# A change to a kernel

A Trainium2 kernel in raw Bass. Each change is traced through the code before it is run; then its result is given, and at the end why.

## The inputs

From the reference program:

~~~python
kernel_name = 'mk_flamingo_gated_d4_seqx_r8_5a9088'
~~~

The reference program's inputs, by name, type and shape:

~~~text
x: float32 [4, 512, 128]
ctx_1024: float32 [4, 77, 128]
mask_Bx1x1xS2_bk0: bool [4, 1, 1, 77]
mask_BxSxS2_bf0: bool [4, 512, 77]
g_xattn: float32 [4]
g_ffn: float32 [4]
L0_xattn_Wq: float32 [128, 128]
L0_xattn_bq: float32 [128]
L0_xattn_Wk: float32 [128, 128]
L0_xattn_bk: float32 [128]
L0_xattn_Wv: float32 [128, 128]
L0_xattn_bv: float32 [128]
L0_xattn_Wo: float32 [128, 128]
L0_xattn_bo: float32 [128]
L0_ffn_w1s: float32 [128, 512]
L0_ffn_w2s: float32 [128, 512]
L0_ffn_w3s: float32 [512, 128]
L0_ffn_W1: float32 [8, 128, 512]
L0_ffn_W2: float32 [8, 128, 512]
L0_ffn_W3: float32 [8, 512, 128]
L0_ffn_Wg: float32 [128, 8]
L1_xattn_Wq: float32 [128, 128]
L1_xattn_Wk: float32 [128, 128]
L1_xattn_Wv: float32 [128, 128]
L1_xattn_Wo: float32 [128, 128]
L1_xattn_rel_bias: float32 [16, 32]
L1_ffn_router_DE: float32 [128, 8]
L1_ffn_w1_eDF: float32 [8, 128, 352]
L1_ffn_w3_eDF: float32 [8, 128, 352]
L1_ffn_w2_eFD: float32 [8, 352, 128]
L1_ffn_ws1_DF: float32 [128, 352]
L1_ffn_ws3_DF: float32 [128, 352]
L1_ffn_ws2_FD: float32 [352, 128]
L2_xattn_wQ_w: float32 [1024, 128]
L2_xattn_wQ_b: float32 [1024]
L2_xattn_wK_w: float32 [1024, 128]
L2_xattn_wK_b: float32 [1024]
L2_xattn_wV_w: float32 [1024, 128]
L2_xattn_wV_b: float32 [1024]
L2_xattn_wOut_w: float32 [128, 1024]
L2_xattn_wOut_b: float32 [128]
L2_ffn_W_exp: float32 [128, 512]
L2_ffn_b_exp: float32 [512]
L2_ffn_up_weights: float32 [9, 256, 2, 2]
L2_ffn_up_bias: float32 [512]
L2_ffn_down_weights: float32 [9, 256, 2, 2]
L2_ffn_W_con: float32 [512, 128]
L2_ffn_b_con: float32 [128]
L2_ffn_down_bias: float32 [128]
L3_xattn_Wq: float32 [128, 128]
L3_xattn_Wkv: float32 [256, 128]
L3_xattn_Wout: float32 [128, 128]
L3_ffn_router_w: float32 [128, 16]
L3_ffn_gate_w: float32 [16, 128, 128]
L3_ffn_up_w: float32 [16, 128, 128]
L3_ffn_down_w: float32 [16, 128, 128]
~~~

## The kernel

This version passes the check below. Parts that the changes do not touch are left out, as marked.

~~~python
import numpy as np
import concourse.bass as bass
from concourse import mybir
from contextlib import ExitStack
P = 128
B, S, SK, D = 4, 512, 77, 128
TOKENS = B * S
TILES = TOKENS // P
QT = S // P
GROUPS = TILES // 4
BK = B * SK
HG = 8
# ... lines 13 to 22 left out
ROUTED_TILES = {l: CHOICES[l] * n for l, n in CHOICE_TILES.items()}
# ... lines 24 to 68 left out
def flamingo_kernel(nc, d, out):
# ... lines 70 to 73 left out
    with ctx:
# ... lines 75 to 84 left out
        keys = sb("keys", B * 16 * SK)
# ... lines 86 to 153 left out
        expert_f = sb("expert_f", ROUTED_TILES[3])
        expert_of = sb("expert_of", ROUTED_TILES[0], i32)
# ... lines 156 to 166 left out
        s = {n: sem(n) for n in (
# ... lines 168 to 171 left out
            "outT_psum", "outT_sbuf", "proj_psum", "x_new", "stats_done", "mask2_copied", "dve_chain", "pool_chain",
            "logits_psum", "rank_psum", "hots_ready", "pos_ready", "weights_ready", "scattered", "scattered_second", "up_psum",
            "act_ready", "hid_ready", "y_psum", "y_taken", "bfly_loaded", "stored",
# ... lines 175 to 177 left out
            "combined", "layer_rstd", "keys_set_v", "keys_set_a", "fold_taken", "half_heads_set", "down_moved", "router_in", "nmr_ready", "xn2_ready", "rT_psum", "rT_sbuf", "gated", "experts_ready")}
# ... lines 179 to 194 left out
            eng.drain().then_inc(s["phase_done"], 1)
            eng.wait_ge(s["phase_done"], ENGINES * no)
        def ends(no):
            return barriers[no] > (barriers[no - 1] if no else 0)
        ATT = {l: dict(layer=l, units=1 if l == 3 else 2) for l in range(4)}
        FFN = {0: dict(E=8, F=HID, act=ACT.Gelu), 1: dict(E=8, F=352, act=ACT.Silu),
               2: dict(E=0, F=HID, act=ACT.Gelu), 3: dict(E=16, F=128, act=ACT.Silu)}
        STREAMED = (0, 1, 3)
        phases, barriers = [], []
        for l in range(4):
            if l < 3:
                phases.append(("keys", l, 0))
            phases.append(("attention", l, 0))
            if l < 2:
                phases += [("shared", l, 0), ("routed", l, 0), ("shared", l, 1)]
            else:
                phases.append(("router", l, 0))
# ... lines 212 to 218 stand in the diff
        def group_range(kind, part):
            if kind == "dense":
                return range(GROUPS)
            return range(0, GROUPS - 1) if part == 0 else range(GROUPS - 1, GROUPS)
        def chunks(F):
            return [(c, min(P, F - c)) for c in range(0, F, P)]
        totals, at = {k: 0 for k in s}, []
        totals |= {f"{name}{k}": 0 for name in ("xin_pairs", "y_pairs") for k in range(2)}
        for kind, l, part in phases:
            at.append(dict(totals))
            if kind == "attention":
                units = TILES * ATT[l]["units"]
                for k in ("xn_ready", "xnT_psum", "xnT_sbuf"):
                    totals[k] += TILES
                if l != 2:
                    for k in ("qT_psum", "qT_sbuf", "out_psum", "out_inverted", "out_scaled", "outT_psum", "outT_sbuf"):
                        totals[k] += TILES
                for k in ("proj_psum", "x_new"):
# ... lines 237 to 255 left out
            if kind == "router" and l == 2:
# ... lines 257 to 259 left out
            if (kind == "shared" and part == 0) or (kind == "router" and l == 3):
# ... lines 261 to 263 left out
            if kind in ("shared", "dense"):
                groups = len(group_range(kind, part))
                jobs = groups * len(chunks(FFN[l]["F"]))
                for k in ("up_psum", "hid_ready") + (("act_ready",) if kind != "dense" else ()):
                    totals[k] += jobs
                for k in ("y_psum", "x_new"):
                    totals[k] += groups
            if kind == "keys" and l != 3:
                totals["mean_var_done"] += 1 if l == 0 else 2
            if kind == "dense":
# ... lines 274 to 276 left out
            if kind == "routed":
                n = ROUTED_TILES[l] // UNIT[l]
                for k in ("xnT_psum", "xnT_sbuf", "weights_ready", "up_psum", "act_ready", "hid_ready", "y_psum", "y_taken"):
# ... lines 280 to 291 left out
        xn_of = {l: xn_all[:, :] for l in range(3)} | {3: keys[:, 2464:2464 + TILES * D]}
        LAG = {0: 4, 1: 4, 3: 5}
        hidT_of = {0: keys[:, 0:4096], 1: keys[:, 0:4096], 2: region_c[:, 0:4096]}
# ... lines 295 to 363 left out
            1: [(ctxT[:, :], d["ctxT"])],
            2: [(wk[:, :], d["L3_xattn_WkT"]), (wv[:, :], d["L3_xattn_WvT"]), (wks[:, :], d["L3_xattn_WkT_swapped"])],
            3: []}
        router_loads = {0: [(router_w[:, 0:8], d["L0_ffn_Wg"])] + tables(8), 1: [(router_w[:, 0:8], d["L1_ffn_router_DE"])],
                        3: [(router_w[:, :], d["L3_ffn_router_w"])] + tables(16)}
        ROUTER_IN = {0: 16 * len(router_loads[0]), 1: 16 * (len(router_loads[0]) + len(router_loads[1])),
                     3: 16 * sum(len(v) for v in router_loads.values())}
        late_loads = {
            0: [(wq[:, :], d["L1_xattn_WqT"]), (wo[:, :], d["L1_xattn_WoT"])],
            1: [(wkT2, d["L2_xattn_WkT"]), (wvT2, d["L2_xattn_WvT"]),
                (dense_bias[0], rows("L2_ffn_b_con").to_broadcast([P, D])), (dense_bias[1], rows("L2_ffn_down_bias").to_broadcast([P, D])),
                (wq2.rearrange("p (c e) -> p c e", e=D), d["L2_xattn_wQ_w"].rearrange("(c p) e -> p c e", p=P)),
                (woT2.rearrange("p (c e) -> p c e", e=D), d["L2_xattn_WoT"].rearrange("(c p) e -> p c e", p=P))],
            2: [(wq[:, :], d["L3_xattn_WqT"]), (wo[:, :], d["L3_xattn_WoT"]), (wqs[:, :], d["L3_xattn_WqT_swapped"])],
            3: []}
        next_experts = {
            0: expert_loads(1, ("L1_ffn_ws1_DF", "L1_ffn_ws3_DF", "L1_ffn_ws2_FD"),
# ... lines 381 to 386 stand in the diff
        RELOADED_KEYS_3 = RELOADED_3 - 16 * len(late_loads[2])
        RELOADED_2 = 16 * sum(len(early_loads[l]) + len(late_loads[l]) for l in range(2))
        K_BANK = {0: 0, 1: 6, 3: 2}
        VJ = B
        KV = {0: dict(kv_psum=0), 1: dict(kv_psum=1 + VJ), 2: dict(kv_psum=2 * (1 + VJ)), 3: dict(kv_psum=2 * (1 + VJ) + 48)}
        HOTS = {0: 0, 1: 1, 3: 2}
        RANKS = HALF * 16
        def ranks_at(h, c):
            at = (6, 152) if h == 0 else (1 + c, 0)
            return bank(at[0], at[1], at[1] + RANKS)
        def totals_at(h, c):
            at = (6, 152 + RANKS + 16 * c) if h == 0 else (1 + c, RANKS)
            return bank(at[0], at[1], at[1] + 16)
        V_TAKEN = {0: 0, 1: VJ, 3: 2 * VJ}
        REPEATED = {0: 0, 1: 1, 3: 2}
        down_T = region_a[:, 0:HID]
        down_result = keys[:, 4096:4096 + HID]
        block = ctx.enter_context(nc.Block())
        def experts_of(eng, l, t):
            E, U = FFN[l]["E"], UNIT[l]
            word = eng.value_load(expert_of[0:1, ds(t, 1)], min_val=0, max_val=E ** U - 1)
# ... lines 408 to 413 left out
        def _(sp):
# ... lines 415 to 424 left out
            for no, (kind, l, sub) in enumerate(phases):
                z = at[no]
                if kind == "keys" and l == 0:
# ... lines 428 to 438 left out
                if kind == "attention":
# ... lines 440 to 455 left out
                if kind == "router" or (kind == "shared" and sub == 0):
# ... lines 457 to 469 left out
                if (kind == "shared" and sub == 1) or kind == "dense":
                    sp.wait_ge(s["reloaded"], 16 * reloads)
                if kind == "keys" and l == 1:
# ... lines 473 to 478 left out
                if kind == "keys" and l == 2:
# ... lines 480 to 491 left out
                if kind == "routed":
# ... lines 493 to 504 left out
                    def store(t, k):
                        sp.wait_ge(s["y_taken"], z["y_taken"] + t + 1)
# ... lines 507 to 531 left out
                    phase_end(sp, barriers[no])
            sp.wait_ge(s["stored"], 16 * GROUPS)
        def scores(k):
            two = psum[:, 2 * k * BANK:(2 * k + 2) * BANK].rearrange("p (a c) -> p a c", a=2)
            return two[:, :, 0:UW // 2].rearrange("p a (h k) -> p a h k", k=SK)
        def by_head(ap):
            return ap.rearrange("p (a h k) -> p a h k", a=2, k=SK)
        def over_keys(ap):
            return ap.rearrange("p (a h o) -> p a h o", a=2, o=1).to_broadcast([P, 2, HG // 2, SK])
        HD = {0: 8, 1: 8, 3: 16}
        TRANSPOSED = 4 * BANK
        OUT, MIX = 6, 7
        @block.tensor
        def _(pe):
            mm, tr = nc.tensor.matmul, nc.tensor.transpose
            def keys_phase(l, z, before):
                if l == 2:
# ... lines 549 to 554 stand in the diff
                pe.wait_ge(s["repeated"], REPEATED[l] + 1)
                for b in range(B):
                    if b >= 2:
                        pe.wait_ge(s["v_taken"], V_TAKEN[l] + b - 1)
                    if l == 1 and b == 1:
                        pe.wait_ge(s["x_new"], before["x_new"])
                    for c in range(NC):
                        o = 2 * BANK + (b % 2) * 2 * BANK + c * D
                        last = mm(psum[:, o:o + D], repeated[:, b * UW + CHUNKS[c]:b * UW + CHUNKS[c] + P], wv[:, :], start=True, stop=True)
                    last.then_inc(s["kv_psum"], 1)
                if l == 0:
                    pe.wait_ge(s["outs_in"], 16 * len(out_loads))
                    pe.wait_ge(s["bv_ready"], 1)
                    mm(bank(1, 0, D), qT[0][:, :], wo[:, :], start=True, stop=False)
                    mm(bank(1, 0, D), ones_row[0:1, :], brow[0:1, 0:D], start=False, stop=True).then_inc(s["rel_psum"], 1)
                if l == 1:
                    pe.wait_ge(s["down_moved"], 1)
# ... lines 572 to 576 left out
                    mm(bank(6, 0, BANK, parts=16), rel_T[:, :], bucket_hot[:, 0:BANK], start=True, stop=True).then_inc(s["rel_psum"], 1)
                    mm(bank(7, 0, DELTAS - BANK, parts=16), rel_T[:, :], bucket_hot[:, BANK:DELTAS], start=True, stop=True)\
                        .then_inc(s["rel_psum"], 1)
            def last_keys():
                for n, w in enumerate((wk, wks)):
                    mm(bank(K_BANK[3] + n, 0, BK), w[:, :], ctxT[:, :], start=True, stop=True).then_inc(s["kv_psum"], 1)
            def last_values(b):
                if b == 0:
                    pe.wait_ge(s["repeated"], REPEATED[3] + 1)
                else:
                    pe.wait_ge(s["v_taken"], V_TAKEN[3] + b)
                for c in range(NC):
                    o = 4 * BANK + c * D
                    last = mm(psum[:, o:o + D], repeated[:, b * UW + CHUNKS[c]:b * UW + CHUNKS[c] + P], wv[:, :], start=True, stop=True)
                last.then_inc(s["kv_psum"], 1)
            def keys_phase2(z, before):
                pe.wait_ge(s["reloaded"], RELOADED_2)
# ... lines 594 to 599 stand in the diff
                    mm(bank(j % 8, 0, BK), w[:, c * P:(c + 1) * P], ctxT[:, :], start=True, stop=True).then_inc(s["kv_psum"], 1)
                for j in range(B * 4):
                    if j < 8:
                        pe.wait_ge(s["k2_taken"], j + 1)
                    else:
                        pe.wait_ge(s["vw_taken_a" if j % 2 else "vw_taken_v"], (j - 8) // 2 + 1)
                    b, g = j // 4, j % 4
                    for i in range(4):
                        h = 8 * (g // 2) + 2 * i + g % 2
                        rows_h = slice(64 * (h % 2), 64 * (h % 2) + 64)
                        o = bank(j % 8, i * D, (i + 1) * D, parts=SK)
                        if h == 0:
                            mm(o, ones_row[0:1, 0:SK], brow[0:1, D:2 * D], start=True, stop=False)
                        last = mm(o, vT2[rows_h, (h // 2) * BK + b * SK:(h // 2) * BK + (b + 1) * SK],
                                  woT2[rows_h, (h // 2) * P:(h // 2 + 1) * P], start=h != 0, stop=True)
                    last.then_inc(s["kv_psum"], 1)
                pe.wait_ge(s["wq_ones"], 1)
# ... lines 617 to 627 left out
            def first_shared_up(l, no):
# ... lines 629 to 634 left out
                shared_steps("shared", 0, l, z)[0](0, 0)
            def attention_phase(l, z, no):
# ... lines 637 to 648 left out
                def score(t, h, k, kt, first_two):
# ... lines 650 to 659 left out
                    for half in range(2):
                        o = bank(2 * k + half, 0, UW // 2)
                        at_k = b * (units * UW) + h * UW + half * (UW // 2)
                        last = mm(o, q[:, :], keys[:, at_k:at_k + UW // 2], start=True, stop=True)
                    last.then_inc(s["scores_psum"], 1)
                def scores_of_both(t):
# ... lines 666 to 669 left out
                    for half in range(2):
                        for h in range(2):
                            rows_h = slice(64 * h, 64 * h + 64)
                            last = mm(bank(2 * h + half, 0, UW // 2), qT[t % 2][rows_h, :],
                                      keys[rows_h, at_k + half * (UW // 2):at_k + (half + 1) * (UW // 2)], start=True, stop=True)
# ... lines 675 to 689 left out
                def attend(t, h, k, first_tile):
# ... lines 691 to 693 left out
                    if h == 0 and not first_tile:
                        if l == 2:
                            pe.wait_ge(s["x_new"], z["x_new"] + t)
# ... lines 697 to 731 left out
                def new_x_read(t):
                    if l != 2 and exists(t, TILES):
                        pe.wait_ge(s["x_new"], z["x_new"] + t + 1)
# ... lines 735 to 744 left out
                if l == 3:
                    pe.wait_ge(s["reloaded"], RELOADED_3)
                    pe.wait_ge(s["x_new"], z["x_new"])
# ... lines 748 to 863 left out
            def router_phase(l, z):
# ... lines 865 to 869 left out
                for g in range(GROUPS):
                    if g >= 2:
                        pe.wait_ge(s["xnT_sbuf"], z["xnT_sbuf"] + g - 1)
                    if g == 1:
                        pe.wait_ge(s["x_new"], z["x_new"])
# ... lines 875 to 905 left out
            def shared_steps(kind, part, l, z):
# ... lines 907 to 909 left out
                groups = group_range(kind, part)
                def up(g, c):
                    j = (g - groups[0]) * C + c
                    c0, cn = cs[c]
                    if j >= 2:
                        pe.wait_ge(s["hid_ready"], z["hid_ready"] + j - 1)
                    tokens = xnT_of[l][:, g * 512:(g + 1) * 512]
                    if kind == "dense":
                        pe.wait_ge(s["xnT_sbuf"], z["xnT_sbuf"] - GROUPS + g + 1)
                        last = mm(bank(j % 2), up_fold[:, c0:c0 + cn], tokens, start=True, stop=True)
                    else:
                        at_w = E * 2 * F + c0
                        mm(bank(j % 2, parts=cn), up_w[l][:, at_w:at_w + cn], tokens, start=True, stop=True)
                        last = mm(bank(2 + j % 2, parts=cn), up_w[l][:, at_w + F:at_w + F + cn], tokens, start=True, stop=True)
                    last.then_inc(s["up_psum"], 1)
                def down(g):
                    n = g - groups[0]
                    pe.wait_ge(s["hid_ready"], z["hid_ready"] + (n + 1) * C)
                    if kind == "dense":
# ... lines 929 to 934 stand in the diff
                            w = down_fold[:, c * D:(c + 1) * D] if kind == "dense" else \
                                down_w[l][0:cn, (E * C + c) * D:(E * C + c + 1) * D]
                            h = ((n % 2) * C + c) * 512 + i * P
                            last = mm(o, hidT_of[l][0:cn, h:h + P], w, start=c == 0, stop=c == C - 1)
                    last.then_inc(s["y_psum"], 1)
                return up, down
            def shared_phase(kind, part, l, z):
                up, down = shared_steps(kind, part, l, z)
                groups = group_range(kind, part)
                if kind == "shared" and part == 0:
                    routes_tail(l, z, up)
                for g in groups:
                    for c in range(len(chunks(FFN[l]["F"]))):
                        if not (kind == "shared" and part == 0 and g == 0):
                            up(g, c)
                        if c == 1 and g > groups[0]:
                            down(g - 1)
                    if kind == "dense" and g < GROUPS - 1:
# ... lines 953 to 976 left out
            def routed_phase(l, z):
# ... lines 978 to 989 left out
                def up(t, k, first_two):
                    pe.wait_ge(s["xnT_sbuf"], z["xnT_sbuf"] + t + 1)
                    pe.wait_ge(s["weights_ready"], z["weights_ready"] + t + 1)
                    if not first_two:
                        pe.wait_ge(s["hid_ready"], z["hid_ready"] + t - 1)
                    for i in range(U):
                        for w in range(2):
                            for c, (c0, cn) in enumerate(chunks(F)):
                                last = mm(bank(2 * w + k, (i * C + c) * P, (i * C + c + 1) * P, parts=cn),
                                          up_now[l][k][:, (2 * i + w) * F + c0:(2 * i + w) * F + c0 + cn], x_T[k][:, i * D:(i + 1) * D], start=True, stop=True)
                    last.then_inc(s["up_psum"], 1)
                def down(t, k, es, first):
                    pe.wait_ge(s["hid_ready"], z["hid_ready"] + t + 1)
                    if not first:
                        pe.wait_ge(s["y_taken"], z["y_taken"] + t)
                    for i, e in enumerate(es):
                        for c, (c0, cn) in enumerate(chunks(F)):
                            last = mm(bank(6, i * D, (i + 1) * D), hid[k][0:cn, (i * C + c) * P:(i * C + c + 1) * P],
                                      down_w[l][0:cn, ds(e * (C * D) + c * D, D)], start=c == 0, stop=c == C - 1)
# ... lines 1009 to 1015 stand in the diff
                def body(i):
                    start = isinstance(i, int) and i == 0
                    for k in range(2):
                        t = 2 * i + k
                        if not exists(t, n):
                            continue
                        es = experts_of(pe, l, t)
                        if exists(t + 2, n):
                            normalised(t + 2, k, False)
                        if exists(t + 1, n):
                            up(t + 1, 1 - k, start and k == 0)
                        down(t, k, es, start and k == 0)
                pairs(pe, n, body)
            for no, (kind, l, sub) in enumerate(phases):
                z = at[no]
                if kind == "keys":
                    keys_phase(l, KV[l], z)
                elif kind == "attention":
                    attention_phase(l, z, no)
                elif kind == "router":
                    router_phase(l, z)
                elif kind in ("shared", "dense"):
                    shared_phase(kind, sub, l, z)
                elif kind == "routed":
# ... lines 1040 to 1043 left out
        def _(act):
# ... lines 1045 to 1058 left out
            def key_heads(l):
                act.wait_ge(s["kT_ready"], REPEATED[l] + 1)
                n, sel = {0: (HG, half_heads), 1: (16, heads8), 3: (8, heads16)}[l]
                for h in range(n):
                    last = run(keys[:, 0:B * n * SK].rearrange("p (b h k) -> p b h k", b=B, k=SK)[:, B // 2:, h, :],
# ... lines 1064 to 1066 left out
            def keys_phase(l, z):
                if l == 2:
# ... lines 1069 to 1074 left out
                    for h in range(1, 16, 2):
                        act.wait_ge(s["kv_psum"], z["kv_psum"] + 32 + h + 1)
                        run(keys[:, :].rearrange("p (b h k) -> p b h k", b=B, k=SK)[:, :, h, :],
# ... lines 1078 to 1085 left out
                if l == 1:
                    act.wait_ge(s["down_moved"], 1)
# ... lines 1088 to 1227 left out
                if l == 3:
                    for a, b in ((TILES - 5, TILES - 2), (TILES - 2, TILES)):
                        done = a > TILES - 5
                        if done:
                            second_norm(l, TILES - 2, attention_z)
                            second_norm(l, TILES - 1, attention_z)
                        act.wait_ge(s["rT_psum"], z["rT_psum"] + done + 1)
                        run(xnT_of[3][:, a * P:b * P], bank(5, P, (1 + b - a) * P), ACT.Copy).then_inc(s["rT_sbuf"], 1)
                    act.wait_ge(s["softmax_done"], 1)
                    run(r["prob"], r["prob"], ACT.Exp).then_inc(s["softmax_done"], 1)
                    return
                repeat_context()
                for g in range(GROUPS):
                    act.wait_ge(s["xnT_psum"], z["xnT_psum"] + g + 1)
                    run(xnT_of[l][:, g * 512:(g + 1) * 512], bank(7 - g % 2), ACT.Copy).then_inc(s["xnT_sbuf"], 1)
            def shared_phase(kind, part, l, z, no):
                cs = chunks(FFN[l]["F"])
# ... lines 1245 to 1250 stand in the diff
                        j = n * C + c
                        h = ((n % 2) * C + c) * 512
                        if tail and l == 1 and 3 <= j < 7:
                            if j == 3:
                                gate(l)
                            for t in range(4 * (j - 3), 4 * (j - 2)):
                                gate_rows(t)
                        act.wait_ge(s["up_psum"], z["up_psum"] + j + 1)
                        run(hidT_of[l][0:cn, h:h + 512], bank(j % 2, parts=cn), FFN[l]["act"])\
                            .then_inc(s["hid_ready" if kind == "dense" else "act_ready"], 1)
                        if kind == "dense" and j == 1:
                            value_ones(3)
                        if kind == "dense" and j == 7:
                            key_heads(3)
                        if tail and j == 0:
                            act.wait_ge(s["rT_psum"], z["rT_psum"] + 1)
                            run(xnT_of[l][:, (TILES - 4) * P:(TILES - 1) * P], bank(5, P, 4 * P), ACT.Copy).then_inc(s["rT_sbuf"], 1)
# ... lines 1268 to 1271 left out
                        if kind == "shared" and part == 1 and l == 0:
# ... lines 1273 to 1276 left out
            def routed_phase(l, z):
# ... lines 1278 to 1288 left out
                def take_y(t, k, first_two):
                    act.wait_ge(s["y_psum"], z["y_psum"] + t + 1)
                    if not first_two:
                        act.wait_ge(y_stored[k], 16 * (z[f"y_pairs{k}"] + (t - k) // 2) if isinstance(t, int) else 16 * z[f"y_pairs{k}"] + (t - k) * 8)
                    run(y[k][:, :], bank(6, 0, U * D), ACT.Copy).then_inc(s["y_taken"], 1)
# ... lines 1294 to 1307 left out
            for no, (kind, l, sub) in enumerate(phases):
                z = at[no]
                if kind == "keys":
                    keys_phase(l, KV[l])
                elif kind == "attention":
                    attention_phase(l, z)
                elif kind == "router":
                    router_phase(l, z, at[no - 1])
                elif kind in ("shared", "dense"):
                    shared_phase(kind, sub, l, z, no)
                elif kind == "routed":
# ... lines 1319 to 1322 left out
        def _(dve):
            tt, copy = nc.vector.tensor_tensor, nc.vector.tensor_copy
# ... lines 1325 to 1352 left out
            def update_x(t, k, y, gate, z):
                nc.vector.scalar_tensor_tensor(x_tile(t), y, tanh_g[:, gate:gate + 1], x_tile(t), ALU.mult, ALU.add)\
                    .then_inc(s["x_new"], 1)
                dve.wait_ge(s["x_new"], z["x_new"] + t + 1)
# ... lines 1357 to 1368 left out
            def add_routed(l, g, before):
                dve.wait_ge(gathered[g], 64 * (l + 1))
                if g == GROUPS - 1:
                    dve.wait_ge(s["x_new"], before["x_new"])
# ... lines 1373 to 1381 left out
            def key_blocks(l, b):
                n, sel = {0: (HG, half_heads), 1: (16, heads8), 3: (8, heads16)}[l]
                return tt(keys[:, b * n * SK:(b + 1) * n * SK].rearrange("p (h k) -> p h k", k=SK),
# ... lines 1385 to 1412 left out
            def keys_phase(l, z, before):
                if l == 2:
# ... lines 1415 to 1421 left out
                    add_routed(1, 0, before)
                    wq3 = wq2.rearrange("p (c e) -> p c e", e=D)
                    link(tt(wq3[:, :, 0:D - 1], wq3[:, :, 0:D - 1], wq3[:, :, D - 1:D].to_broadcast([P, 8, D - 1]), ALU.subtract))
                    copy(wq3[:, :, D - 1:D], colk2[:, 0:8].rearrange("p (c e) -> p c e", e=1)).then_inc(s["wq_ones"], 1)
                    for j in range(0, B * 4, 2):
                        if j in (6, 12):
                            add_routed(1, j // 6, before)
                        dve.wait_ge(s["kv_psum"], z["kv_psum"] + 16 + j + 1)
                        copy(vw_group(j), bank(j % 8, parts=SK).rearrange("p (i e) -> p i e", e=D)).then_inc(s["vw_taken_v"], 1)
                    for h in range(0, 16, 2):
                        if h == 4:
                            add_routed(1, 3, before)
                            nc.vector.memset(xn_all[:, :].rearrange("p (t e) -> p t e", e=D)[:, :, 0:1], 1.0)
                        dve.wait_ge(s["kv_psum"], z["kv_psum"] + 32 + h + 1)
                        nc.vector.tensor_scalar(keys[:, :].rearrange("p (b h k) -> p b h k", b=B, k=SK)[:, :, h, :],
# ... lines 1437 to 1442 left out
                if l == 0:
# ... lines 1444 to 1447 left out
                    copy(qT[0][:, :], cols[:, 2:3].to_broadcast([P, D])).then_inc(s["bv_ready"], 1)
# ... lines 1449 to 1454 left out
                else:
                    link(copy(kT[:, :], bank(K_BANK[1], 0, BK)))
                    dve.wait_ge(s["down_moved"], 1)
                nc.vector.memset(stepped[:, 0:1], 0.0).then_inc(s["kT_ready"], 1)
                for b in range(B):
# ... lines 1460 to 1464 left out
                    if l == 1:
                        add_routed(0, b, before)
# ... lines 1467 to 1470 left out
            def attention_phase(l, z):
# ... lines 1472 to 1529 left out
                def scale_out(t, k):
# ... lines 1531 to 1537 left out
                    if l < 2 and t >= 4:
                        copy(r["logit"][:, (t - 4) * 8:(t - 3) * 8], bank(OUT, 256, 264))
# ... lines 1540 to 1542 left out
                def new_x(t, k):
# ... lines 1544 to 1547 left out
                    if l == 3 and 3 <= t < TILES - 2:
                        copy(r["logit"][:, (t - 3) * 16:(t - 2) * 16], bank(OUT, 136, 152))
# ... lines 1550 to 1644 left out
            def router_phase(l, z):
# ... lines 1646 to 1648 left out
                link(copy(r["logit"][:, (TILES - 5) * 16:TILES * 16], bank(0, 0, 5 * 16)))
# ... lines 1650 to 1694 left out
            def choice_counts(h, c):
                copy(r_bf[0][:, c * RANKS:(c + 1) * RANKS], hot_of(h, c))
                nc.vector.tensor_tensor_scan(r_bf[1][:, c * RANKS:(c + 1) * RANKS], rc["carry"][:, 0:RANKS], hot_of(h, c), 0.0, ALU.mult, ALU.add)\
                    .then_inc(s["hots_ready"], 1)
            def choice_ranks(h, c):
                dve.wait_ge(s["rank_psum"], HOTS[3] + 2 * h + c + 1)
                tt(r[f"scan{c + 1}"][:, 0:RANKS], ranks_at(h, c), hot_of(h, c), ALU.mult)
                link(copy(r_m[f"both{h}" if c else f"first{h}"][:, :], totals_at(h, c)))
# ... lines 1703 to 1712 left out
            def choice_places(h, c):
# ... lines 1714 to 1721 left out
                copy(half_tiles(pos[c], h), pf).then_inc(s["pos_ready"], 1)
            def choice_experts(h):
                n = CHOICE_TILES[3]
                words = n // UNIT[3]
                of_half, over = expert_f[:, h * n:(h + 1) * n], slots_over.rearrange("p (n e) -> p n e", e=16)
# ... lines 1727 to 1732 left out
                copy(expert_of[:, h * words:(h + 1) * words], r_m["kp"][:, 0:words]).then_inc(s["experts_ready"], 1)
# ... lines 1734 to 1752 left out
            def routes(l, z, gate_hid):
# ... lines 1754 to 1766 left out
                link(copy(r["logit"][:, (TILES - 4) * E:W], bank(OUT, 256, 256 + 4 * E)))
# ... lines 1768 to 1771 left out
                link(nc.vector.reduce_max(r_m["m2"][:, :], tile_major, AX.X))
                link(tt(by_tile(hot), tile_major, over_experts(r_m["m2"][:, :]), ALU.is_equal))
                copy(r_bf[0][:, 0:W], hot)
                nc.vector.tensor_tensor_scan(r_bf[1][:, 0:W], rc["carry"][:, 0:W], hot, 0.0, ALU.mult, ALU.add).then_inc(s["hots_ready"], 1)
                gate_hid(2)
                dve.wait_ge(s["rank_psum"], HOTS[l] + 1)
                rank, total = bank(OUT, 0, W), bank(OUT, W, W + E)
                link(tt(by_expert(work), over_tiles(total), by_expert(rc["step"][:, 0:W]), ALU.is_gt))
                link(nc.vector.reduce_sum(r_m["nt"][:, 0:E], by_expert(work), AX.X))
                link(nc.vector.tensor_tensor_scan(r_m["cum"][:, 0:E], ones16[:, 0:E], r_m["nt"][:, 0:E], 0.0, ALU.mult, ALU.add))
                link(tt(r_m["base"][:, 0:E], r_m["cum"][:, 0:E], r_m["nt"][:, 0:E], ALU.subtract))
                link(nc.vector.scalar_tensor_tensor(by_expert(work), over_tiles(r_m["base"][:, 0:E]), float(P), by_expert(rank), ALU.mult, ALU.add))
                link(tt(work, work, hot, ALU.mult))
                link(nc.vector.reduce_sum(r_m["sr"][:, :], by_tile(work), AX.X))
                copy(pos[0][:, :], r_m["sr"][:, :]).then_inc(s["pos_ready"], 1)
                over = bank(7, 0, n * E).rearrange("p (n e) -> p n e", e=E)
                link(tt(over, r_m["cum"][:, 0:E].rearrange("p (n e) -> p n e", n=1).to_broadcast([P, n, E]),
# ... lines 1789 to 1795 stand in the diff
                groups = group_range(kind, part)
                def new_x(g):
                    n = g - groups[0]
                    dve.wait_ge(s["y_psum"], z["y_psum"] + n + 1)
                    x_group = x[:, g * 512:(g + 1) * 512]
                    if kind == "dense":
                        dve.wait_ge(s["x_biased"], TILES + (4 * (g + 1) if g < GROUPS - 1 else TILES - 3))
                    y = bank((6 if kind == "dense" else 4) + n % 2)
                    nc.vector.scalar_tensor_tensor(x_group, y, tanh_g[:, 4 + l:5 + l], x_group, ALU.mult, ALU.add)\
                        .then_inc(s["x_new"], 1)
                    if kind == "dense":
                        dve.wait_ge(s["x_new"], z["x_new"] + n + 1)
                        for t in range(4 * g, 4 * g + 4):
                            tile_stats(t, t % 2, z["stats_done"] + t)
                def gate_hid(g, c):
                    n, cn = g - groups[0], cs[c][1]
                    j = n * C + c
# ... lines 1813 to 1816 left out
                tail = kind == "shared" and part == 0
# ... lines 1818 to 1821 left out
                if kind == "dense":
                    last_values(0)
                    last_keys()
                for g in groups:
                    if kind == "dense" and g:
                        last_values(g)
                    for c in range(C):
                        if kind != "dense" and not (tail and g == 0 and c < 3):
                            gate_hid(g, c)
                        if c == 2 and g > groups[0]:
                            new_x(g - 1)
                new_x(groups[-1])
            def routed_phase(l, z):
                n = ROUTED_TILES[l] // UNIT[l]
                def gate(t, k):
                    dve.wait_ge(s["act_ready"], z["act_ready"] + t + 1)
                    for parts, a, b in hidden_parts(l):
                        last = tt(hid[k][0:parts, a:b], hid[k][0:parts, a:b], bank(2 + k, a, b, parts=parts), ALU.mult)
                    last.then_inc(s["hid_ready"], 1)
                def weights(t, k):
                    W = 2 * FFN[l]["F"]
                    for i, e in enumerate(experts_of(dve, l, t)):
                        last = copy(up_now[l][k][:, i * W:(i + 1) * W], up_w[l][:, ds(e * W, W)])
# ... lines 1845 to 1851 stand in the diff
                    for k in range(2):
                        t = 2 * i + k
                        if not exists(t, n):
                            continue
                        gate(t, k)
                        if exists(t + 2, n):
                            weights(t + 2, k)
                pairs(dve, n, body)
            def combine_phase(l):
                choice_weights()
                for g in range(GROUPS):
                    cols_g = slice(g * 512, (g + 1) * 512)
                    dve.wait_ge(gathered[g], 64 * 4)
                    for buf, w in ((xn_all, "w1"), (keys, "w2")):
                        y3 = buf[:, cols_g].rearrange("p (t e) -> p t e", e=D)
                        link(tt(y3, y3, r_m[w][:, 4 * g:4 * g + 4].rearrange("p (t e) -> p t e", e=1).to_broadcast([P, 4, D]), ALU.mult))
                        last = nc.vector.scalar_tensor_tensor(x[:, cols_g], buf[:, cols_g], tanh_g[:, 4 + l:5 + l], x[:, cols_g], ALU.mult, ALU.add)
# ... lines 1869 to 1871 left out
            for no, (kind, l, sub) in enumerate(phases):
                z = at[no]
                if kind == "keys":
# ... lines 1875 to 1877 left out
                elif kind == "attention":
                    attention_phase(l, z)
                elif kind == "router":
                    router_phase(l, z)
                elif kind in ("shared", "dense"):
                    shared_phase(kind, sub, l, z)
                elif kind == "routed":
# ... lines 1885 to 1890 left out
        def _(pool):
# ... lines 1892 to 1983 left out
                        .then_inc(s["nmr_ready"], 1)
            def layer_rstd(a, b, counted):
                pool.wait_ge(s["mean_var_done"], counted)
                mean, var = (mean_var[:, 2 * a:2 * b].rearrange("p (t c) -> p t c", c=2)[:, :, c] for c in range(2))
                link(nc.gpsimd.tensor_scalar(var_eps[:, a:b], var, EPS, None, ALU.add))
                link(tt(rstd[:, a:b], var_eps[:, a:b], minus_half[:, a:b], ALU.pow))
                link(tt(minus_mean[:, a:b], mean, rstd[:, a:b], ALU.mult))
                nc.gpsimd.tensor_scalar(minus_mean[:, a:b], minus_mean[:, a:b], -1.0, None, ALU.mult).then_inc(s["layer_rstd"], 1)
            for no, (kind, l, sub) in enumerate(phases):
                z = at[no]
                if kind == "keys" and l in (1, 2):
                    layer_rstd(0, TILES - 4, z["mean_var_done"] + 1)
                elif kind == "keys" and l == 0:
                    pool.wait_ge(s["mean_var_done"], z["mean_var_done"] + 1)
                    link(nc.gpsimd.tensor_scalar(var_eps[:, :], mean_var[:, :].rearrange("p (t c) -> p t c", c=2)[:, :, 1],
                                                 EPS, None, ALU.add))
                    link(tt(rstd[:, :], var_eps[:, :], minus_half[:, :], ALU.pow))
# ... lines 2001 to 2006 stand in the diff
                elif kind == "attention" and l == 0:
                    def bias_to_x(t):
                        pool.wait_ge(s["xn_ready"], z["xn_ready"] + t + 1)
                        tt(x[:, t * D:(t + 1) * D], x[:, t * D:(t + 1) * D], bias_x[:, :], ALU.add).then_inc(s["x_biased"], 1)
                    fold_half = up_butterfly()
                    halves, early, spread = 2 * STAGES, 2, 13
                    for t in range(3):
                        bias_to_x(t)
                    for n in range(early):
                        fold_half(n // 2, n % 2)
                    for t in range(TILES):
                        tile_rstd(t, t % 2, z, z)
                        if t + 3 < TILES:
                            bias_to_x(t + 3)
                        if t < spread:
                            for n in range(early + (halves - early) * t // spread, early + (halves - early) * (t + 1) // spread):
                                fold_half(n // 2, n % 2)
                elif kind == "dense" or (kind == "attention" and l == 3):
# ... lines 2025 to 2029 left out
                elif kind == "attention" and l == 1:
# ... lines 2031 to 2046 left out
                elif kind == "attention" and l == 2:
# ... lines 2048 to 2082 left out
                elif kind == "shared" and sub == 0:
# ... lines 2084 to 2088 left out
                                pool.wait_ge(s["gated"], t + 1)
                            pool.indirect_dma_start(sorted_in[c], bass.IndirectOffsetOnAxis(ap=pos[c][:, t:t + 1], axis=0),
                                                    xn_of[l][:, t * D:(t + 1) * D], None).then_inc(s["scattered"], 16)
                elif kind == "routed" and l == 3:
                    pool.wait_ge(s["slots_zeroed"], 32)
                    for h in range(2):
                        for c in range(2):
                            pool.wait_ge(s["pos_ready"], HOTS[3] + 2 * h + c + 1)
                            for t in range(h * HALF, (h + 1) * HALF):
                                pool.indirect_dma_start(sorted_in[h], bass.IndirectOffsetOnAxis(ap=pos[c][:, t:t + 1], axis=0),
                                                        xn_of[3][:, t * D:(t + 1) * D], None).then_inc(s["scattered_second" if h else "scattered"], 16)
                    for h in range(2):
                        for k in range(2):
                            pool.wait_ge(y_stored[k], 16 * (z[f"y_pairs{k}"] + (h + 1) * CHOICE_TILES[3] // UNIT[3] // 2))
                        for t in range(h * HALF, (h + 1) * HALF):
                            for c in range(2):
                                pool.indirect_dma_start((keys if c else xn_all)[:, t * D:(t + 1) * D], None, sorted_out[3][h],
# ... lines 2106 to 2111 stand in the diff
                    phase_end(pool, barriers[no])
def kernel(**inputs):
    import numpy as _np
    import concourse.bacc as _bacc
    from concourse import mybir as _mybir
    from concourse.bass_utils import run_bass_kernel_spmd as _run
    a = {k: _np.asarray(v) for k, v in inputs.items()}
    T = lambda m: _np.ascontiguousarray(_np.swapaxes(m, -1, -2))
    keep = {"g_xattn", "g_ffn"}
    g = {k: a[k] for k in a if k in keep or (k.startswith("L") and k not in (
        "L1_xattn_Wq", "L1_xattn_Wk", "L1_xattn_Wv", "L1_xattn_Wo", "L1_xattn_rel_bias", "L2_xattn_wK_w", "L2_xattn_wV_w",
        "L2_xattn_wOut_w", "L2_ffn_W_con", "L3_xattn_Wq", "L3_xattn_Wkv", "L3_xattn_Wout"))}
    g["x"] = a["x"].reshape(TOKENS, D)
    g["ctxT"] = T(a["ctx_1024"].reshape(BK, D))
    g["ctxT_backwards"] = T(a["ctx_1024"][:, ::-1].reshape(BK, D))
    for n in ("Wq", "Wk", "Wv", "Wo"):
        g[f"L1_xattn_{n}T"] = T(a[f"L1_xattn_{n}"])
# ... lines 2129 to 2150 left out
~~~

## The check

Each version is built for the chip and then run in the instruction-level simulator with its race detector on. The run must end, and the outputs must be finite and agree with the reference within bounds. A version can fail by a data race, a semaphore race, a deadlock, NaN or inf, wrong values, a read of memory that it has not written, or a refusal by the build. The simulator fills memory that was never written with NaN and refuses most reads of bytes that still belong to an earlier tile.

## Change 1, to the kernel above

~~~diff
--- before.py
+++ after.py
@@ -212,7 +212,7 @@
                 phases += [("dense", l, 0)] if l == 2 else [("routed", l, 0), ("combine", l, 0)]
         for kind, l, part_ in phases:
             before = barriers[-1] if barriers else 0
-            joined = kind == "attention" or (kind == "router" and l == 2) or (kind == "shared" and part_ == 1) or (kind == "keys" and l in (1, 2)) or kind == "dense" \
+            joined = kind == "attention" or (kind == "router" and l == 2) or kind == "shared" or (kind == "routed" and l < 2) or (kind == "keys" and l in (1, 2)) or kind == "dense" \
                 or (kind in ("router", "routed") and l == 3)
             barriers.append(before if joined else before + 1)
         UNIT = {0: 1, 1: 1, 3: 4}
@@ -381,6 +381,7 @@
                             ("L1_ffn_w1_eDF", "L1_ffn_w3_eDF", "L1_ffn_w2_eFD")),
             1: [], 2: expert_loads(3, None, ("L3_ffn_gate_w", "L3_ffn_up_w", "L3_ffn_down_w")), 3: []}
         RELOADED_1 = 16 * (len(early_loads[0]) + len(late_loads[0]))
+        EXPERTS_READY = {0: 1, 1: 2, 3: 4}
         EXPERTS_3 = 16 * sum(len(v) for v in next_experts.values())
         LAYER_RSTD = {1: 0, 2: 2}
         RELOADED_3 = 16 * sum(len(early_loads[l]) + len(late_loads[l]) for l in range(3))
@@ -549,6 +550,8 @@
                     return keys_phase2(z, before)
                 if l == 0:
                     pe.wait_ge(s["keys_in"], 16 * len(key_loads))
+                if l == 1:
+                    pe.wait_ge(s["y_taken"], before["y_taken"])
                 mm(bank(K_BANK[l], 0, BK), wk[:, :], ctxT[:, :], start=True, stop=True).then_inc(s["kv_psum"], 1)
                 if l == 0:
                     pe.wait_ge(s["values_in"], 16 * len(value_loads))
@@ -594,6 +597,7 @@
                 for j in range(16):
                     if j == 4:
                         pe.wait_ge(s["x_new"], before["x_new"])
+                        pe.wait_ge(s["y_taken"], before["y_taken"])
                     if j >= 8:
                         pe.wait_ge(s["v2_taken"], j - 8 + 1)
                     w, c = (wvT2, j) if j < 8 else (wkT2, j - 8)
@@ -929,6 +933,8 @@
                         pe.wait_ge(s["xnT_sbuf"], z["xnT_sbuf"])
                     if n >= 2:
                         pe.wait_ge(s["x_new"], z["x_new"] + n - 1)
+                    if kind == "shared" and part == 1 and n == 0:
+                        pe.wait_ge(s["x_new"], z["x_new"])
                     for i in range(4):
                         o = bank((6 if kind == "dense" else 4) + n % 2, i * D, (i + 1) * D)
                         for c, (c0, cn) in enumerate(cs):
@@ -1009,7 +1015,7 @@
                     last.then_inc(s["y_psum"], 1)
                 if l == 3:
                     pe.wait_ge(s["experts_loaded"], EXPERTS_3)
-                    pe.wait_ge(s["experts_ready"], 2)
+                pe.wait_ge(s["experts_ready"], EXPERTS_READY[l])
                 normalised(0, 0, True)
                 normalised(1, 1, False)
                 up(0, 0, True)
@@ -1245,6 +1251,8 @@
                 C = len(cs)
                 groups = group_range(kind, part)
                 tail = kind == "shared" and part == 0
+                if kind == "shared" and part == 1 and l == 0:
+                    act.wait_ge(s["down_moved"], 1)
                 for g in groups:
                     for c, (c0, cn) in enumerate(cs):
                         n = g - groups[0]
@@ -1789,7 +1797,7 @@
                         slot_no[:, 0:n * E].rearrange("p (n e) -> p n e", e=E), ALU.is_le))
                 link(nc.vector.reduce_sum(expert_f[:, 0:n], over, AX.X))
                 link(nc.vector.tensor_scalar(expert_f[:, 0:n], expert_f[:, 0:n], float(E - 1), None, ALU.min))
-                copy(expert_of[:, 0:n], expert_f[:, 0:n])
+                copy(expert_of[:, 0:n], expert_f[:, 0:n]).then_inc(s["experts_ready"], 1)
             def shared_phase(kind, part, l, z):
                 cs = chunks(FFN[l]["F"])
                 C = len(cs)
@@ -1845,7 +1853,7 @@
                     last.then_inc(s["weights_ready"], 1)
                 if l == 3:
                     dve.wait_ge(s["experts_loaded"], EXPERTS_3)
-                    dve.wait_ge(s["experts_ready"], 2)
+                dve.wait_ge(s["experts_ready"], EXPERTS_READY[l])
                 weights(0, 0)
                 weights(1, 1)
                 def body(i):
@@ -2001,6 +2009,7 @@
                     link(tt(minus_mean[:, :], mean_var[:, :].rearrange("p (t c) -> p t c", c=2)[:, :, 0], rstd[:, :], ALU.mult))
                     link(nc.gpsimd.tensor_scalar(minus_mean[:, :], minus_mean[:, :], -1.0, None, ALU.mult))
                 elif kind == "routed" and l == 0:
+                    pool.wait_ge(s["y_psum"], z["y_psum"])
                     load(keys[:, 0:HID], d["L2_ffn_W_conT"])
                     butterfly(keys[:, 0:HID], down_result, down_result, [keys[:, 1024:1280], keys[:, 1280:1536]],
                               d["L2_ffn_down_weights"], [keys[:, 1536:2560], keys[:, 2560:3584]], 1, list(range(STAGES))[::-1], True)
@@ -2106,6 +2115,7 @@
                                                         bass.IndirectOffsetOnAxis(ap=pos[c][:, t:t + 1], axis=0)).then_inc(gathered[t // 4], 16)
                 elif kind == "shared" and sub == 1:
                     if l == 0:
+                        pool.wait_ge(s["weights_ready"], z["weights_ready"])
                         nc.gpsimd.tensor_copy(down_T[:, :], down_result).then_inc(s["down_moved"], 1)
                     gather(l, z)
                 if ends(no):
~~~

### Trace

1. The diff, hunk by hunk:
 - `joined` now also covers every `shared` phase and `routed` for l < 2, so the ends of shared/0, routed 0 and routed 1 lose their drain and `phase_done` wait.
 - `EXPERTS_READY = {0: 1, 1: 2, 3: 4}` is new.
 - PE in keys 1 waits `y_taken` before bank 6.
 - PE in `keys_phase2` waits `y_taken` at j == 4.
 - PE's first down of shared/1 waits `x_new` at `z`, for bank 4.
 - PE and DVE in routed wait `experts_ready` for all layers.
 - ACT in shared/1 of layer 0 waits `down_moved`, for `keys`.
 - `routes` increments `experts_ready` on the `expert_of` copy.
 - Pool in routed 0 waits `y_psum` before loading into `keys[:, 0:HID]`.
 - Pool waits `weights_ready` before writing `down_T` in region_a.

2. Barrier numbering. keys 0 gives barriers[0] = 1. Attention of every layer, shared and routed of layers 0 and 1, keys 1 and 2, router of layer 2, dense, and router and routed of layer 3 then keep 1. `ends(no)` uses the same list on every engine, so `ENGINES * no` stays consistent. No hang comes from the numbering.

3. `experts_ready` counts. Layer 0 `routes` gives 1 and layer 1 gives 2. `choice_experts(h)` adds one for each of two halves, giving 4. All increments come from DVE in program order. With the old constant 2, layer 3 would have been released early, but the changed constant is 4. PE and DVE wait before `experts_of`, whose value_load reads `expert_of`. The increment sits on the copy itself and therefore fires on completion. Closed, with no second incrementing engine.

4. PSUM banks from shared/0 into routed. Does `up(0, 0, True)` overwrite banks 0 and 2 that are still being read? Layer 0 has F = HID and C = 4 (4096 = 2·4·512), with groups 0..2 and jobs 0..11. The last `down` waits `hid_ready` at z + 12. Each increment follows `act_ready` (ACT read bank j % 2) and the DVE product with bank 2 + j % 2. PE issues routed work after that wait. Layer 1 has C = 3 and 9 jobs, and the same wait covers 9. Banks 0 to 3 close.

5. Bank 6 in routed. `down(0)` has `first` true and no `y_taken` wait. The last earlier readers of bank 6 are `rank` and `total` inside `routes`, both ahead of the `expert_of` copy on DVE through the `link` chain. PE's `experts_ready` wait covers them. Bank 7, used by `over`, is covered by the same increment.

6. Bank 4. The last shared/0 group has n = 2, so y lies in bank 4, and `new_x(2)` on DVE may still read it when PE enters routed. PE's printed routed matmuls write banks 0 to 3 and 6 only. The bank of `normalised` is left out. Its third argument is True only for t = 0, which resembles a single buffer released by `experts_ready`, but the bank itself cannot be read here. The next printed write to bank 4 is the shared/1 `down`, n = 0. There the added `x_new` wait at z (which takes in the three group increments of shared/0) orders it after `new_x(2)`. That write closes.

7. Banks from routed into shared/1. `up(3, 0)` and `up(3, 1)` have j < 2 and no wait. The last routed `down` waited `hid_ready` for all n tiles, so ACT and DVE have finished banks 0 to 3. Bank 4 is closed above.

8. Bank 6 after routed. `take_y` on ACT reads bank 6 for the last tile. Keys 1 writes `bank(K_BANK[1])` = bank 6, with `before` = `at[no]` whose `y_taken` is the full total. In `keys_phase2` j = 0..3 use banks 0 to 3, already released by shared/1 `hid_ready`. j = 4 waits `x_new` for bank 4 and `y_taken` ahead of j = 6. Closed in both.

9. `keys` in layer 0. Pool loads W_conT and runs the butterfly over columns 0 to 3584, with the result at 4096. Does PE still read hidT in columns 0 to 4096? `z["y_psum"]` for routed 0 is the count after shared/0, three groups. The third increment is on the last matmul of `down(2)`, and the Trainium skill (TensorE page) states matmuls complete in program order. ACT and DVE writes to hidT precede those matmuls through `hid_ready`. Closed.

10. Reverse direction. ACT in shared/1 writes hidT columns 0 to 2047 (n = 0), which the butterfly may still use. ACT now waits `down_moved` ≥ 1, incremented by Pool's copy of `down_result` after the butterfly. DVE's `gate_hid` follows ACT through `act_ready`, and PE follows `hid_ready`. Circular wait? Pool needs `weights_ready` at the routed total; DVE reaches it inside routed, which never waits for `down_moved`. No cycle.

11. `down_T` = region_a[:, 0:HID]. Pool waits `weights_ready` at z of shared/1, which includes every routed tile. The increment is on the last copy of a tile, so the DVE reads of `up_w` experts are over. The shared weights start at column `E * 2 * F` = 8192 of `up_w`, beyond HID columns. PE's routed matmuls read `up_now`, not `up_w`. The exact placement in region_a is left out, but the wait fits it.

12. Pool against Pool. The copy reads `down_result`, which the butterfly wrote with a drain between before. Is the butterfly's last write waited for? Its body is left out. The GPSIMD page of the Trainium skill says consecutive Pool instructions are no barrier between cores, and the `weights_ready` wait says nothing about Pool's own writes. Printed Pool helpers use `link` around dependent steps. This stays unproven rather than shown broken.

13. Layer 1. hidT slot 0 is rewritten by ACT in shared/1 after `up_psum` z + 1, a PE increment after the shared/0 downs, so PE's reads are complete. `pos`, `expert_of` and sorted buffers are reused only after `add_routed` has waited `gathered`, which feeds the next attention.

14. DMA ordering. The bodies of SP's routed loads and of `gather(l, z)` are left out. A drain on SP would not itself have waited for the data of SP's own DMAs, so orders on that data must already come from elsewhere. `store` prints its `y_taken` wait.

15. Forecast. Every printed crossing of a removed barrier finds a wait with the right count. The riskiest new access is the Pool load into `keys[:, 0:HID]`, closed by `pool.wait_ge(s["y_psum"], z["y_psum"])`. The remaining exposure is a race in unprinted lines: the `normalised` bank, the butterfly's last write, or a reload. A pass is the likelier result.

Verdict before the run: it passes the check (chance of passing: 66 in 100).

### Result

The version passed the check.

## Why change 1 passed

A near version failed with a data race:

~~~text
RaceCondition: Single-core race (core 0)
WRITE(keys) without proper synchronization with prior op READ(keys) which is PE instruction #521, but this WRITE is only synchronized with PE instructions through #516. The current op is SDMA packets on SWDGE queue 0 (qPoolDynamic) engines 0,1,2,3,4,5,6,7,8,9,10,11,12,13,14,15 (#29 on engine 0).
Prior Instruction I-1257 :  PE Matmult wait:S[hid_ready]>=4 out=[dt.float32@psum_set+2048:[[4096, 128], [1, 128]]] in=[dt.float32@region_a_set+13312:[[13824, 128], [1, 128]], dt.float32@keys_set:[[4928, 128], [1, 128]]] start_tensor_calc=True stop_tensor_calc=False tile_size=(128, 128) tile_position=(0, 0) 
[cut]
~~~

From that version to this one (the hunks that bear on the fault; 8 others are left out):

~~~diff
--- before.py
+++ after.py
@@ -1246,4 +1252,6 @@
                 groups = group_range(kind, part)
                 tail = kind == "shared" and part == 0
+                if kind == "shared" and part == 1 and l == 0:
+                    act.wait_ge(s["down_moved"], 1)
                 for g in groups:
                     for c, (c0, cn) in enumerate(cs):
@@ -2002,4 +2010,5 @@
                     link(nc.gpsimd.tensor_scalar(minus_mean[:, :], minus_mean[:, :], -1.0, None, ALU.mult))
                 elif kind == "routed" and l == 0:
+                    pool.wait_ge(s["y_psum"], z["y_psum"])
                     load(keys[:, 0:HID], d["L2_ffn_W_conT"])
                     butterfly(keys[:, 0:HID], down_result, down_result, [keys[:, 1024:1280], keys[:, 1280:1536]],
~~~

The place most easily broken is layer 0's `keys`. In shared/0, `hidT_of[0]` is `keys[:, 0:4096]`. In routed 0, Pool loads `L2_ffn_W_conT` into `keys[:, 0:HID]`. Extending `joined` removes the drain and `phase_done` wait between them.

The near version lacks `pool.wait_ge(s["y_psum"], z["y_psum"])`. Its message names a SWDGE write to `keys` against PE #521, with Pool synchronised only through #516. The prior instruction is a Matmult that waits `hid_ready>=4`, reads `keys_set` at offset 0 and writes PSUM element 2048, which is bank 4. That is the first matmul of `down(0)`: n = 0, C = 4, i = 0, c = 0.

At routed 0, `z["y_psum"]` is 3, one increment for each of groups 0, 1 and 2, each on the last matmul of a `down`. The Trainium skill's TensorE page says matmuls complete in program order, so the third increment covers every read of `hidT`. The rule is the message's: a write must be ordered after the earlier reads of the same bytes.

In the reverse direction, `act.wait_ge(s["down_moved"], 1)` keeps shared/1's hidden values off the butterfly's scratch. The near version lacks this too, but what its absence alone would give was not run. The pass is a simulator result.

On a chip. No chip run of this version is shown, and a pass in the simulator leaves that open.

The trace in hindsight. The forecast was right. Step 9 decided it: it found Pool's load over `hidT`, recounted `z["y_psum"]` as three groups and closed the hazard that the near version hit. Step 10 closed the opposite direction.

Steps 6, 11, 12, 13 and 14 rest partly on left-out lines: the bank of `normalised`, the placement in region_a, the butterfly's last write, the reuse of `pos` and the sorted buffers, and SP's loads. Step 14 looks only at whether DMA data has landed; the removed barrier also ordered other engines' reads before SP's later DMAs, which it does not test. The simulator pass settles these doubts for the checker only.

To carry over. When a phase barrier is removed and a DMA of the next phase writes a buffer that the previous phase reuses as scratch, check that the issuing engine is ordered after the last read of that buffer, here by a wait on a count incremented by the last matmul reading it, and that the next writer waits for the scratch use to end.
